# A change to a kernel

A Trainium2 kernel in Tile. Each change is traced through the code before it is run; then its result is given, and at the end why.

## The inputs

The reference program's inputs, by name, type and shape:

~~~text
L0_attn_x: float32 [4, 1024, 128]
L0_attn_time_decay: float32 [1, 1, 128]
L0_attn_time_first: float32 [1, 1, 128]
L0_attn_time_mix_k: float32 [1, 1, 128]
L0_attn_time_mix_v: float32 [1, 1, 128]
L0_attn_time_mix_r: float32 [1, 1, 128]
L0_attn_Wk: float32 [128, 128]
L0_attn_Wv: float32 [128, 128]
L0_attn_Wr: float32 [128, 128]
L0_attn_Wo: float32 [128, 128]
L0_ffn_w_gate: int32 [384, 128]
L0_ffn_w_up: int32 [384, 128]
L0_ffn_w_down: int32 [128, 384]
L1_attn_Wq: float32 [128, 128]
L1_attn_bq: float32 [128]
L1_attn_Wk: float32 [128, 128]
L1_attn_bk: float32 [128]
L1_attn_Wv: float32 [128, 128]
L1_attn_bv: float32 [128]
L1_attn_Wo: float32 [128, 128]
L1_attn_bo: float32 [128]
L1_ffn_ln_gamma: float32 [128]
L1_ffn_ln_beta: float32 [128]
L1_ffn_abel_w: float32 [128, 128]
L1_ffn_abel_b: float32 [128]
L1_ffn_moe_gate_w: float32 [128, 8]
L1_ffn_moe_gate_b: float32 [8]
L1_ffn_ew1: float32 [8, 128, 256]
L1_ffn_eb1: float32 [8, 256]
L1_ffn_ew2: float32 [8, 256, 128]
L1_ffn_eb2: float32 [8, 128]
L1_ffn_gens: float32 [3, 128, 128]
L1_ffn_gc_w: float32 [256, 1]
L1_ffn_gc_b: float32 [1]
~~~

## The kernel

This version passes the check below. Parts that the changes do not touch are left out, as marked.

~~~python
from contextlib import ExitStack
import numpy as np
import concourse.bacc as bacc
import concourse.bass as bass
import concourse.tile as tile
from concourse import mybir
from concourse._compat import with_exitstack
from concourse.bass_utils import run_bass_kernel_spmd
F32 = mybir.dt.float32
F32R = mybir.dt.float32r
BF16 = mybir.dt.bfloat16
I32 = mybir.dt.int32
U32 = mybir.dt.uint32
AF = mybir.ActivationFunctionType
ALU = mybir.AluOpType
AX = mybir.AxisListType
PSUM = bass.MemoryType.PSUM
P = 128
B, T, D = 4, 1024, 128
NT = T // P
HID = 384
NHB = HID // P
H, DH = 16, 8
E, EH = 8, 256
NROT = 3
NS = 2 * T // P + E - 1
NE = D + 2
WB = EH + 2 * NE + 2
WBT = WB + NE // 2
NSQ = 19
LN_EPS = 1e-5
FEPS = 1e-6
NEG = -1e38
SIGCAP = 35.0
CH = 512
NC = T // CH
TC = CH // P
MW = TC * NE
MB = 36
ORDER = None
OFFSETS = (0.0, 20.0, 40.0, 60.0, 5.0)
_C = {}
def _const_pack():
    cols = []
    pos = 0
    def add(name, a):
        nonlocal pos
        a = np.asarray(a, np.float32).reshape(P, -1)
        _C[name] = (pos, a.shape[1])
        pos += a.shape[1]
        cols.append(a)
    p = np.arange(P)
    add("ident", np.eye(P))
    add("tri", p[:, None] <= p[None, :])
    add("ones", np.ones((P, P)))
    add("mask32", (p[:, None] % 32) <= np.arange(32)[None, :])
    add("heads", (p[:, None] // DH) == np.arange(H)[None, :])
    add("smask", ((p[:, None] % 32) // DH) == (np.arange(32)[None, :] // DH))
    normal = np.arange(NT)[None, :] * P + p[:, None] + 1.0
    add("normal", normal)
    add("inormal", np.float32(1.0) / normal.astype(np.float32))
    add("ekey", np.broadcast_to(E - np.arange(E), (P, E)))
    add("mhalf", np.full((P, NT), -0.5))
    add("stri", p[:, None] < p[None, :])
    add("cap", np.broadcast_to(128.0 * np.arange(E), (P, E)))
    add("tidx", np.broadcast_to(np.arange(NS), (P, NS)))
    return np.concatenate(cols, axis=1)
_CONST = _const_pack()
@with_exitstack
def body(ctx, tc, ap, out):
    nc = tc.nc
    V, S, G, PE = nc.vector, nc.scalar, nc.gpsimd, nc.tensor
    cp = ctx.enter_context(tc.tile_pool(name="cp", bufs=1))
    wp = ctx.enter_context(tc.tile_pool(name="wp", bufs=1))
    sp = ctx.enter_context(tc.tile_pool(name="sp", bufs=2))
    ps = ctx.enter_context(tc.tile_pool(name="ps", bufs=2, space=PSUM))
    prep_ctx = ExitStack()
    pp_ = prep_ctx.enter_context(tc.tile_pool(name="pp", bufs=2))
    fp = []
    dp = ctx.enter_context(tc.tile_pool(name="dp", bufs=1, space=bass.MemoryType.DRAM))
    SPE = [mybir.EngineType.SP]
    def sb(shape, dt, tag, bufs=1):
        return sp.tile(shape, dt, tag=f"{tag}{cur[0]}", name=nm(tag), bufs=bufs)
    cnt = [0]
    def nm(s):
        cnt[0] += 1
        return f"{s}_{cnt[0]}"
    cur = [0]
    def mid(n, dt=F32):
        if cur[0] == B:
            return pp_.tile([P, MW], dt, tag="mx", name=nm(n), bufs=8)
        return sp.tile([P, MW], dt, tag="m", name=nm(n), bufs=MB)
    def pst(tag):
        return ps.tile([P, 512], F32, tag="q", name=nm(tag), bufs=8)
    cst = cp.tile([P, _CONST.shape[1]], F32, name="cst")
    x = cp.tile([P, B, NT, D], F32, name="x")
    xin = ap["x"].rearrange("b (t p) d -> p b t d", p=P)
    nc.sync.dma_start(x[:, 0], xin[:, 0])
    nc.scalar.dma_start(cst, ap["cst"])
    def C(name):
        o, n = _C[name]
        return cst[:, o:o + n]
    ident = C("ident")
    def load(name, shape, dt=F32, tag=None, eng=None):
        t = wp.tile(shape, dt, name=nm(name)) if tag is None else mid(name, dt)[:, :shape[1]]
        (eng or nc.sync).dma_start(t, ap[name])
        return t
    def split(src, shape, name):
        hi = wp.tile(shape, F32R, name=nm(name + "h"))
        lo = wp.tile(shape, F32R, name=nm(name + "l"))
        S.activation(hi, src, AF.Copy)
        V.tensor_tensor(lo, src, hi, ALU.subtract)
        return hi, lo
    def mm3(o, w, c0, c1, yh, yl, start=True, stop=True):
        wh, wl = w
        PE.matmul(o, wh[:, c0:c1], yh, start=start, stop=False)
        PE.matmul(o, wh[:, c0:c1], yl, start=False, stop=False)
        PE.matmul(o, wl[:, c0:c1], yh, start=False, stop=stop)
    def ffn0_weights():
# ... lines 120 to 128 left out
        wd = wp.tile([P, NHB, D], F32, name="wd")
# ... lines 130 to 135 left out
    def rwkv_weights():
        r = {}
        r["vec"] = vec = load("rvec", [P, 5])
        om = wp.tile([P, 3], F32, name="om")
        V.tensor_scalar(om, vec[:, 2:5], -1.0, 1.0, ALU.mult, ALU.add)
        wdec = wp.tile([P, 1], F32, name="wdec")
# ... lines 142 to 154 left out
    def bias_rows(dst, full, n):
        V.memset(dst, 0.0)
        res = full
        for i in range(3):
            piece = mid("brp", BF16)[:, :n]
            V.tensor_copy(piece, res)
            q = 32 * i
            V.tensor_copy(dst[q:q + 1, :], piece[q:q + 1, :])
            if i < 2:
                nxt = mid("brr")[:, :n]
                V.tensor_tensor(nxt, res, piece, ALU.subtract)
                res = nxt
    onesb = wp.tile([65, P], BF16, name="onesb")
    V.memset(onesb, 1.0)
    def flow_weights():
# ... lines 170 to 174 left out
        bkv = wp.tile([P, 2 * D], F32, name="fbkv")
# ... lines 176 to 179 left out
        r["bo"] = wp.tile([65, D], BF16, name="borow")
        bias_rows(r["bo"], bo, D)
        return r
    NA = D + E
    def expm_weights():
        A = mid("gens")[:, :NROT * D].rearrange("p (i d) -> p i d", d=D)
# ... lines 186 to 188 left out
        def tr(src):
            pt = pst("T")
            for i in range(NROT):
                PE.transpose(pt[:, i * D:(i + 1) * D], src[:, i, :], ident)
            dst = mid("xm_t")[:, :NROT * D].rearrange("p (i d) -> p i d", d=D)
            S.activation(dst, pt[:, :NROT * D].rearrange("p (i d) -> p i d", d=D), AF.Copy)
            return dst
        def mul(lt, r):
            pm = pst("C")
            for i in range(NROT):
                PE.matmul(pm[:, i * D:(i + 1) * D], lt[:, i, :], r[:, i, :], start=True, stop=True)
            return pm[:, :NROT * D].rearrange("p (i d) -> p i d", d=D)
        at = tr(a0)
# ... lines 202 to 217 left out
        F = mid("xm_f")[:, :NROT * D].rearrange("p (i d) -> p i d", d=D)
        V.tensor_tensor(F, a0, mul(a2t, h), ALU.add)
        for _ in range(NSQ):
# ... lines 221 to 223 left out
            F = F2
# ... lines 225 to 241 left out
    def moe_weights():
        r = {}
        R = yield from expm_weights()
        gb = load("lgb", [P, 2])
        gamma, beta = gb[:, 0:1], gb[:, 1:2]
        ag = load("agw", [P, NA], tag="agw")
# ... lines 248 to 250 left out
        bb = mid("bb")[:, :P]
        V.tensor_copy(bb, beta.to_broadcast([P, P]))
        pm = pst("C")
        PE.matmul(pm[:, :NA], bb, ag, start=True, stop=True)
        agb = mid("agb")[:, :NA]
        nc.sync.dma_start(agb, ap["agb"].partition_broadcast(P))
        V.tensor_tensor(agb, agb, pm[:, :NA], ALU.add)
        r["agb"] = wp.tile([65, NA], BF16, name="agrow")
        bias_rows(r["agb"], agb, NA)
        gca = wp.tile([P, D], F32, name="gca")
        nc.sync.dma_start(gca, ap["gca"].partition_broadcast(P))
        r["gca"] = gca
        gcb = wp.tile([P, 1], F32, name="gcb")
        nc.sync.dma_start(gcb, ap["gcb"].partition_broadcast(P))
        V.tensor_scalar(gcb, gcb, 0.5, None, ALU.mult)
        r["gcb"] = gcb
        b1 = load("eb1", [P, E * 2], tag="eb1")
        blob = dp.tile([E, P, WBT], F32, name="blob")
        for e in range(E):
            w12 = mid("ew12")[:, :2 * EH].rearrange("p (e h) -> p e h", h=EH)
            nc.sync.dma_start(w12[:, 0], ap["ew1"][:, e, :])
            nc.sync.dma_start(w12[:, 1], ap["ew2"][:, e, :])
            wb = pp_.tile([P, WBT], F32, tag="wbp", name=nm("wbp"), bufs=3)
            V.tensor_scalar(wb[:, :EH], w12[:, 0], gamma, None, ALU.mult)
            pw = pst("A")
            for k in range(2):
                PE.matmul(pw[:, k * NE:(k + 1) * NE], w12[:, 1, k * P:(k + 1) * P], R, start=True, stop=True)
                PE.matmul(pw[:, 2 * NE + k:2 * NE + k + 1], w12[:, 0, k * P:(k + 1) * P], beta, start=True, stop=True)
            S.activation(wb[:, EH:EH + 2 * NE], pw[:, :2 * NE], AF.Copy)
            V.tensor_tensor(wb[:, WB - 2:WB], b1[:, 2 * e:2 * e + 2], pw[:, 2 * NE:2 * NE + 2], ALU.add)
            nc.sync.dma_start(blob[e, :, :WB], wb[:, :WB])
            yield 1.5
        b2t = load("eb2", [P, E], tag="eb1")
        pm = pst("C")
        PE.matmul(pm[:E, :NE], b2t, R, start=True, stop=True)
        res = mid("b2r")[:E, :NE]
        V.tensor_copy(res, pm[:E, :NE])
        b2p = mid("b2p", BF16)[:E, :3 * NE].rearrange("e (i n) -> e i n", n=NE)
        for i in range(3):
            V.tensor_copy(b2p[:, i, :], res)
            if i < 2:
                nxt = mid("b2r")[:E, :NE]
                V.tensor_tensor(nxt, res, b2p[:, i, :], ALU.subtract)
                res = nxt
        nc.sync.dma_start(blob[:, 0:3, WB:], b2p.bitcast(F32))
        zt = mid("zt")[:, :WBT - WB]
        V.memset(zt, 0.0)
        for e in range(E):
            nc.sync.dma_start(blob[e, 3:, WB:], zt[:P - 3, :])
        r["blob"] = blob
        r["zbuf"] = [dp.tile([NS * P, D], F32, name=f"zbuf{b}") for b in range(B)]
        r["obuf"] = [dp.tile([NS * P, NE], F32, name=f"obuf{b}") for b in range(B)]
        zz = mid("zz")[:, :D]
        V.memset(zz, 0.0)
        for b in range(B):
            nc.sync.dma_start(r["zbuf"][b].rearrange("(n p) d -> p n d", p=P),
                              zz.unsqueeze(1).to_broadcast([P, NS, D]))
        r["stri"] = wp.tile([P, P], BF16, name="strib")
        V.tensor_copy(r["stri"], C("stri"))
        r["ones"] = wp.tile([P, P], BF16, name="onesbb")
        V.memset(r["ones"], 1.0)
        return r
    def stats(b, inner=False):
        st = sb([P, NT, 6], F32, "st")
        for t in range(NT):
            V.bn_stats(st[:, t, :], x[:, b, t, :])
        s = sb([P, 8, NT], F32, "lns")
        nmean, var, dl, rs = s[:, 0], s[:, 1], s[:, 2], s[:, 3]
        V.tensor_tensor(nmean, st[:, :, 1], st[:, :, 4], ALU.add)
        V.tensor_tensor(dl, st[:, :, 1], st[:, :, 4], ALU.subtract)
        V.tensor_scalar(nmean, nmean, -0.5, None, ALU.mult)
        V.tensor_tensor(var, st[:, :, 2], st[:, :, 5], ALU.add)
        V.tensor_tensor(dl, dl, dl, ALU.mult)
        V.tensor_scalar(dl, dl, 0.25, LN_EPS, ALU.mult, ALU.add)
        V.scalar_tensor_tensor(s[:, 4], var, 1.0 / D, dl, ALU.mult, ALU.add)
        G.tensor_tensor(rs, s[:, 4], C("mhalf"), ALU.pow)
        if not inner:
            return nmean, rs, None, None
        V.tensor_tensor(s[:, 5], rs, rs, ALU.mult)
        V.tensor_scalar(s[:, 6], s[:, 5], -LN_EPS, 1.0 + LN_EPS, ALU.mult, ALU.add)
        G.tensor_tensor(s[:, 7], s[:, 6], C("mhalf"), ALU.pow)
        V.tensor_tensor(s[:, 7], s[:, 7], rs, ALU.mult)
        sc = sb([P, 2, NT], F32, "lnx")
        V.tensor_scalar(sc[:, 0], rs, 0.5, 1.0, ALU.mult, ALU.add)
        V.scalar_tensor_tensor(sc[:, 1], rs, 0.5, nmean, ALU.mult, ALU.mult)
        return nmean, s[:, 7], sc[:, 0], sc[:, 1]
    def tok(n):
        return mid(n)[:, :CH].rearrange("p (t d) -> p t d", d=D)
    def norm_T(b, c, nmean, rs, yh, yl, eng):
        y = tok("y")
        for i in range(TC):
            t = TC * c + i
            eng.tensor_scalar(y[:, i, :], x[:, b, t, :], nmean[:, t:t + 1], rs[:, t:t + 1], ALU.add, ALU.mult)
        pt = pst("T")
        for i in range(TC):
            PE.transpose(pt[:, i * P:(i + 1) * P], y[:, i, :], ident)
        S.activation(yh, pt, AF.Copy)
        V.tensor_tensor(yl, pt, yh, ALU.subtract)
        return y
    def xchunk(b, c):
        return x[:, b, TC * c:TC * c + TC, :].rearrange("p t d -> p (t d)")
    def ffn0(b):
        nmean, rs, _, _ = stats(b)
        yield 1.0
        for c in range(NC):
            yh = mid("yh", F32R)[:, :CH]
            yl = mid("yl", F32R)[:, :CH]
            norm_T(b, c, nmean, rs, yh, yl, G)
            yield 0.5
            hid = []
            for hb in range(NHB):
                pg = pst("A")
                mm3(pg, fw["w_gate"], hb * P, hb * P + P, yh, yl)
                sg = mid("sg")[:, :CH]
                S.activation(sg, pg, AF.Silu, scale=1.0 / 127.0)
                pu = pst("F")
                mm3(pu, fw["w_up"], hb * P, hb * P + P, yh, yl)
                V.tensor_tensor(sg, sg, pu, ALU.mult)
                hid.append(sg)
                yield 1.3
            pc = pst("C")
            for t in range(TC):
                for hb in range(NHB):
                    PE.matmul(pc[:, t * P:(t + 1) * P], hid[hb][:, t * P:(t + 1) * P], fw["w_down"][:, hb, :],
                              start=hb == 0, stop=hb == NHB - 1)
            xs = xchunk(b, c)
            V.scalar_tensor_tensor(xs, pc, 0.5 / (127.0 * 127.0), xs, ALU.mult, ALU.add)
            yield 2.6
    def rwkv(b):
        rw = need("rw")
        nmean, rs, _, _ = stats(b)
# ... lines 382 to 385 left out
        for c in range(NC):
# ... lines 387 to 454 left out
            S.activation(r0, den, AF.Ln)
            S.activation(r0, r0, AF.Exp, scale=-1.0)
            V.scalar_tensor_tensor(den, den, -1.0, r0, ALU.mult, ALU.mult)
            V.scalar_tensor_tensor(r0, den, 2.0, r0, ALU.add, ALU.mult)
            V.tensor_tensor(e1, e1, r0, ALU.mult)
            pc = pst("C")
            for t in range(TC):
                PE.matmul(pc[:, t * P:(t + 1) * P], e1[:, t * P:(t + 1) * P], rw["rWo"], start=True, stop=True)
            xs = xchunk(b, c)
            V.tensor_tensor(xs, xs, pc, ALU.add)
            yield 2.0
    def moe(b, ff):
        mw = need("mw")
        nmean, rs, xs_s, xs_t = stats(b, inner=True)
        yield 1.0
        g = sb([P, 10, NT], F32, "gsm")
        m1, m2, w2, w1, gl, ga, gm, kmax = (g[:, i] for i in range(8))
        lg = sb([P, NT, E], F32, "lg")
        zs_, abs_ = [], []
        for c in range(NC):
            zh = mid("yh", F32R)[:, :CH]
            zl = mid("yl", F32R)[:, :CH]
            zs_.append(norm_T(b, c, nmean, rs, zh, zl, V))
            ab = tok("abel")
            abs_.append(ab)
            for t2 in range(TC // 2):
                pc = pst("C").rearrange("p (a n) -> p a n", a=2)
                t0 = TC * c + 2 * t2
                for i in range(2):
                    ts_ = slice((2 * t2 + i) * P, (2 * t2 + i + 1) * P)
                    o = pc[:, i, :NA]
                    PE.matmul(o, zh[:, ts_], mw["ag"][0], start=True, stop=False)
                    PE.matmul(o, zh[:, ts_], mw["ag"][1], start=False, stop=False)
                    PE.matmul(o, zl[:, ts_], mw["ag"][0], start=False, stop=False)
                    PE.matmul(o, onesb, mw["agb"], start=False, stop=True)
                V.tensor_copy(lg[:, t0:t0 + 2, :], pc[:, :, D:NA])
                S.activation(ab[:, 2 * t2:2 * t2 + 2, :], pc[:, :, :D], AF.Gelu)
                yield 0.8
        def bc(a):
            return a.unsqueeze(2).to_broadcast([P, NT, E])
        ek = C("ekey").unsqueeze(1).to_broadcast([P, NT, E])
        oh = sb([P, 2, NT, E], F32, "oh")
        for i, m in ((0, m1), (1, m2)):
            V.tensor_reduce(m, lg, AX.X, ALU.max)
            o = oh[:, i]
            V.tensor_tensor(o, lg, bc(m), ALU.is_equal)
            V.tensor_tensor(o, o, ek, ALU.mult)
            V.tensor_reduce(kmax, o, AX.X, ALU.max)
            V.tensor_tensor(o, o, bc(kmax), ALU.is_equal)
            if i == 0:
                V.scalar_tensor_tensor(lg, o, NEG, lg, ALU.mult, ALU.add)
        yield 1.5
        oa = sb([P, NT, E], BF16, "oa")
        V.tensor_tensor(oa, oh[:, 0], oh[:, 1], ALU.add)
        pc = pst("C")
        rk = pc[:, :NT * E].rearrange("p (t e) -> p t e", e=E)
        cn = pc[:, NT * E:NT * E + E]
        PE.matmul(rk, mw["stri"], oa, start=True, stop=False, skip_group_check=True)
        for t in range(NT - 1):
            PE.matmul(rk[:, t + 1:, :], mw["ones"], oa[:, t:t + 1, :].to_broadcast([P, NT - 1 - t, E]),
                      start=False, stop=t == NT - 2, skip_group_check=True)
        for t in range(NT):
            PE.matmul(cn, mw["ones"], oa[:, t, :], start=t == 0, stop=t == NT - 1, skip_group_check=True)
        cmp_ = sb([P, E, E], F32, "cmp")
        V.tensor_tensor(cmp_, cn.unsqueeze(2).to_broadcast([P, E, E]), C("cap").unsqueeze(1).to_broadcast([P, E, E]),
                        ALU.is_gt)
        nt = sb([P, 3, E], F32, "ntl")
        V.tensor_reduce(nt[:, 0], cmp_, AX.X, ALU.add)
        V.tensor_tensor_scan(nt[:, 1], C("ones")[:, :E], nt[:, 0], 0.0, ALU.mult, ALU.add)
        V.tensor_tensor(nt[:, 2], nt[:, 1], nt[:, 0], ALU.subtract)
        rks = sb([P, NT, E], F32, "rks")
        V.scalar_tensor_tensor(rks, nt[:, 2].unsqueeze(1).to_broadcast([P, NT, E]), float(P), rk, ALU.mult, ALU.add)
        sl = sb([P, 2, NT, E], F32, "sl")
        V.tensor_tensor(sl, oh, rks.unsqueeze(1).to_broadcast([P, 2, NT, E]), ALU.mult)
        slf = sb([P, 2, NT], F32, "slf")
        V.tensor_reduce(slf, sl, AX.X, ALU.add)
        sli = sb([P, 2, NT], I32, "sli")
        V.tensor_copy(sli, slf)
        tc_ = sb([P, NS, E], F32, "tcmp")
        V.tensor_tensor(tc_, nt[:, 1].unsqueeze(1).to_broadcast([P, NS, E]),
                        C("tidx").unsqueeze(2).to_broadcast([P, NS, E]), ALU.is_le)
        tef = sb([P, NS], F32, "tef")
        V.tensor_reduce(tef, tc_, AX.X, ALU.add)
        te = sb([P, NS], I32, "te")
        V.tensor_scalar(te, tef, float(E - 1), None, ALU.min)
        yield 1.5
        key = f"sc{ff}_{b}"
        zbuf, obuf = mw["zbuf"][b], mw["obuf"][b]
        for t in range(NT):
            for k in range(2):
                r = G.indirect_dma_start(out=zbuf[:, :],
                                         out_offset=bass.IndirectOffsetOnAxis(ap=sli[:, k, t:t + 1].bitcast(U32), axis=0),
                                         in_=zs_[t // TC][:, t % TC, :], in_offset=None)
                tc.declare_no_dep(r.ins, group=key, reason="the slots of different tokens differ")
                tc.add_to_no_dep_group(key, r.ins)
            if t % 2:
                yield 1.5
        V.tensor_tensor(w2, m2, m1, ALU.subtract)
        S.activation(w2, w2, AF.Tanh, scale=0.5)
        V.tensor_scalar(w1, w2, -0.5, 0.5, ALU.mult, ALU.add)
        V.tensor_scalar(w2, w2, 0.5, 0.5, ALU.mult, ALU.add)
        junk = sp.tile([P, D], F32, tag="junk", name=nm("junk"), bufs=1)
        for t in range(NT):
            V.scalar_tensor_tensor(junk, abs_[t // TC][:, t % TC, :], 1.0, mw["gca"], ALU.mult, ALU.mult,
                                   accum_out=gl[:, t:t + 1])
        yield 1.0
        zv = zbuf.rearrange("(n p) d -> p n d", p=P)
        ov = obuf.rearrange("(n p) d -> p n d", p=P)
        for n0 in range(0, NS, 4):
            nn = min(4, NS - n0)
            zs = tok("zs")
            nc.sync.dma_start(zs[:, :nn], zv[:, n0:n0 + nn, :])
            pt = pst("T")
            for i in range(nn):
                PE.transpose(pt[:, i * P:(i + 1) * P], zs[:, i, :], ident)
            zT = mid("zT")
            V.tensor_copy(zT[:, :nn * P], pt[:, :nn * P])
            osb = mid("osb").rearrange("p (n d) -> p n d", d=NE)
            for i0 in range(0, nn, 2):
                pc = pst("C").rearrange("p (a n) -> p a n", a=2)
                n2 = min(2, nn - i0)
                for i in range(n2):
                    n = n0 + i0 + i
                    ev = nc.values_load(te[0:1, n:n + 1], engines=SPE, min_val=0, max_val=E - 1,
                                        skip_runtime_bounds_check_because="clamped to the last expert on the chip")
                    wb = sp.tile([P, WBT], F32, tag="wbt", name=nm("wbt"), bufs=6)
                    nc.sync.dma_start(wb, mw["blob"][bass.ds(ev, 1), :, :].rearrange("a p n -> (a p) n"))
                    pa = pst("AF"[n % 2])
                    hh = sp.tile([P, 2, P], F32, tag="mh", name=nm("mh"), bufs=6)
                    for k in range(2):
                        PE.matmul(pa[:, k * P:(k + 1) * P], wb[:, k * P:(k + 1) * P],
                                  zT[:, (i0 + i) * P:(i0 + i + 1) * P], start=True, stop=True)
                        S.activation(hh[:, k], pa[:, k * P:(k + 1) * P], AF.Gelu, bias=wb[:, WB - 2 + k:WB - 1 + k])
                    for k in range(2):
                        PE.matmul(pc[:, i, :NE], hh[:, k], wb[:, EH + k * NE:EH + (k + 1) * NE], start=k == 0, stop=False)
                    PE.matmul(pc[:, i, :NE], mw["ones"][0:3, :], wb[0:3, WB:].bitcast(BF16), start=False, stop=True)
                    yield 1.1
                V.tensor_copy(osb[:, i0:i0 + n2, :], pc[:, :n2, :NE])
            nc.sync.dma_start(ov[:, n0:n0 + nn, :], osb[:, :nn])
        eo = {}
        for c in range(NC):
            for k in range(2):
                eo[k, c] = e_ = mid("eo").rearrange("p (t d) -> p t d", d=NE)
                for i in range(TC):
                    t = TC * c + i
                    G.indirect_dma_start(out=e_[:, i, :], out_offset=None, in_=obuf[:, :],
                                         in_offset=bass.IndirectOffsetOnAxis(ap=sli[:, k, t:t + 1].bitcast(U32), axis=0))
                yield 2.0
        for c in range(NC):
            ts_ = slice(TC * c, TC * c + TC)
            for k, w in ((0, w1), (1, w2)):
                V.tensor_tensor(kmax[:, ts_], eo[k, c][:, :, D], w[:, ts_], ALU.mult)
                V.tensor_tensor(gl[:, ts_], gl[:, ts_], kmax[:, ts_], ALU.add)
            S.activation(gl[:, ts_], gl[:, ts_], AF.Tanh, scale=0.5, bias=mw["gcb"])
            V.tensor_scalar(ga[:, ts_], gl[:, ts_], -0.25, 0.25, ALU.mult, ALU.add)
            V.tensor_scalar(gm[:, ts_], gl[:, ts_], 0.25, 0.25, ALU.mult, ALU.add)
            V.tensor_tensor(w1[:, ts_], w1[:, ts_], gm[:, ts_], ALU.mult)
            V.tensor_tensor(w2[:, ts_], w2[:, ts_], gm[:, ts_], ALU.mult)
            for i in range(TC):
                t = TC * c + i
                xt = x[:, b, t, :]
                S.activation(xt, xt, AF.Identity, scale=xs_s[:, t:t + 1], bias=xs_t[:, t:t + 1])
                V.scalar_tensor_tensor(xt, abs_[c][:, i, :], ga[:, t:t + 1], xt, ALU.mult, ALU.add)
                V.scalar_tensor_tensor(xt, eo[0, c][:, i, :D], w1[:, t:t + 1], xt, ALU.mult, ALU.add)
                V.scalar_tensor_tensor(xt, eo[1, c][:, i, :D], w2[:, t:t + 1], xt, ALU.mult, ALU.add)
            yield 2.0
    qexp = []
    def flow(b):
        aw = need("aw")
        nmean, rs, _, _ = stats(b)
        yield 1.0
        ones = C("ones")[:, 0:1].to_broadcast([P, CH])
        m32 = C("mask32").unsqueeze(1).to_broadcast([P, 8, 32])
        car = sb([P, 4], F32, "fcar")
        cs_prev = st_prev = None
        def dots(a, c2):
            pc = pst("C")
            o = pc[:, :2 * TC * H].rearrange("p (s t h) -> p s t h", s=2, h=H)
            for s_, src in ((0, a), (1, c2)):
                for t in range(TC):
                    PE.matmul(o[:, s_, t, :], src[:, t * P:(t + 1) * P], C("heads"), start=True, stop=True)
            return o
        def widen(src):
            wd = mid("fwd")[:, :CH]
            S.activation(wd.rearrange("p (a d) -> p a d", d=DH),
                         src.rearrange("p t h -> p (t h)").unsqueeze(2).to_broadcast([P, TC * H, DH]), AF.Copy)
            pt = pst("T")
            for i in range(TC):
                PE.transpose(pt[:, i * P:(i + 1) * P], wd[:, i * P:(i + 1) * P], ident)
            return pt
        def scan(dst, src, j, c):
            V.tensor_tensor_scan(dst, ones, src, FEPS if c == 0 else car[:, j:j + 1], ALU.mult, ALU.add)
            if c < NC - 1:
                V.tensor_copy(car[:, j:j + 1], dst[:, CH - 1:CH])
        for c in range(NC):
# ... lines 650 to 760 left out
            for t0 in range(0, TC, 2):
# ... lines 762 to 784 left out
                osb = fp[0].tile([P, 4, CH // 2], F32, tag=f"fosb{b}", name=nm("fosb"), bufs=1)
# ... lines 786 to 820 left out
    def prep():
        done["rw"] = rwkv_weights()
        yield 2.0
        done["mw"] = yield from moe_weights()
        done["aw"] = flow_weights()
        prep_ctx.close()
        fp.append(ctx.enter_context(tc.tile_pool(name="fp", bufs=1)))
        for i in range(B):
            qexp.append(fp[0].tile([P, 4, CH // 2], F32, name=f"qexp{i}"))
            G.memset(qexp[i], 0.0)
        yield 2.0
    prep_g = prep()
    def need(n):
        me = cur[0]
        cur[0] = B
        while n not in done:
            next(prep_g)
        cur[0] = me
        return done[n]
    xo = out.rearrange("b (t p) d -> p b t d", p=P)
    def stream(b):
        yield from ffn0(b)
        yield from rwkv(b)
        yield from ffn0(b)
        yield from moe(b, 0)
        yield from flow(b)
        yield from moe(b, 1)
        nc.sync.dma_start(xo[:, b], x[:, b])
    gens = [stream(b) for b in range(B)] + [prep_g]
    live = {i: OFFSETS[i] for i in range(B + 1)}
    todo = list(ORDER or ())
    while live:
        i = todo.pop(0) if todo else min(live, key=live.get)
        if i not in live:
            continue
        cur[0] = i
        try:
            live[i] += next(gens[i])
        except StopIteration:
            del live[i]
def kernel(**inputs):
    a = {n: np.asarray(v) for n, v in inputs.items()}
    f = {
        "x": a["L0_attn_x"],
        "cst": _CONST,
        "w_gate": a["L0_ffn_w_gate"].T,
        "w_up": a["L0_ffn_w_up"].T,
        "w_down": a["L0_ffn_w_down"].T.reshape(NHB, P, D).transpose(1, 0, 2),
        "rvec": np.stack([a["L0_attn_time_" + n].reshape(-1) for n in ("decay", "first", "mix_k", "mix_v", "mix_r")], 1),
        "rWk": a["L0_attn_Wk"].T,
        "rWv": a["L0_attn_Wv"].T,
        "rWr": a["L0_attn_Wr"].T,
        "rWo": a["L0_attn_Wo"].T,
        "fWqkv": np.concatenate([a["L1_attn_W" + n] for n in "qkv"], 1),
        "fWo": a["L1_attn_Wo"],
        "fbqk": np.stack([a["L1_attn_bq"], a["L1_attn_bk"]], 1),
        "fbkv": np.concatenate([a["L1_attn_bk"], a["L1_attn_bv"]]),
        "fbo": a["L1_attn_bo"],
        "lgb": np.stack([a["L1_ffn_ln_gamma"], a["L1_ffn_ln_beta"]], 1),
        "agw": np.concatenate([a["L1_ffn_abel_w"], a["L1_ffn_moe_gate_w"]], 1),
        "agb": np.concatenate([a["L1_ffn_abel_b"], a["L1_ffn_moe_gate_b"]]),
        "ew1": a["L1_ffn_ew1"].transpose(1, 0, 2),
        "eb1": a["L1_ffn_eb1"].reshape(E * 2, P).T,
        "ew2": a["L1_ffn_ew2"].transpose(2, 0, 1),
        "eb2": a["L1_ffn_eb2"].T,
        "gens": a["L1_ffn_gens"].transpose(1, 0, 2),
        "gcm": a["L1_ffn_gc_w"].reshape(2, D).T,
        "gca": a["L1_ffn_gc_w"].reshape(2, D)[0],
        "gcb": a["L1_ffn_gc_b"],
    }
    nc = bacc.Bacc("TRN2", target_bir_lowering=False, num_devices=1)
    arrays, ap = {}, {}
    for n, v in f.items():
        v = np.ascontiguousarray(v)
        arrays["in_" + n] = v
        ap[n] = nc.dram_tensor("in_" + n, v.shape, mybir.dt.from_np(v.dtype), kind="ExternalInput").ap()
    out = nc.dram_tensor("out", (B, T, D), F32, kind="ExternalOutput").ap()
    with tile.TileContext(nc) as tc:
        body(tc, ap, out)
    r = run_bass_kernel_spmd(nc, [arrays], core_ids=[0])
    return r.results[0]["out"]
~~~

## The check

Each version is built for the chip and then run in the instruction-level simulator with its race detector on. The run must end, and the outputs must be finite and agree with the reference within bounds. A version can fail by a data race, a semaphore race, a deadlock, NaN or inf, wrong values, a read of memory that it has not written, or a refusal by the build. The simulator fills memory that was never written with NaN and refuses most reads of bytes that still belong to an earlier tile. Tile gives a tile its slot at its first write; tiles of one tag take their slots in the order in which the code first writes them, while other ready work may be reordered; a deadlock over slots is found when the kernel is built.

## Change 1, to the kernel above

~~~diff
--- before.py
+++ after.py
@@ -23,10 +23,11 @@
 H, DH = 16, 8
 E, EH = 8, 256
 NROT = 3
-NS = 2 * T // P + E - 1
+B2 = 2
+NT2 = B2 * NT
+NS = 2 * NT2 + E - 1
 NE = D + 2
 WB = EH + 2 * NE + 2
-WBT = WB + NE // 2
 NSQ = 19
 LN_EPS = 1e-5
 FEPS = 1e-6
@@ -36,9 +37,10 @@
 NC = T // CH
 TC = CH // P
 MW = TC * NE
-MB = 36
-ORDER = None
-OFFSETS = (0.0, 20.0, 40.0, 60.0, 5.0)
+MB = 18
+QB = 4
+LAG = 4.0
+OFFSETS = (0.0, 40.0, 0.0)
 _C = {}
 def _const_pack():
     cols = []
@@ -62,7 +64,8 @@
     add("ekey", np.broadcast_to(E - np.arange(E), (P, E)))
     add("mhalf", np.full((P, NT), -0.5))
     add("stri", p[:, None] < p[None, :])
-    add("cap", np.broadcast_to(128.0 * np.arange(E), (P, E)))
+    add("cap", np.broadcast_to(128.0 * np.arange(NT2), (P, NT2)))
+    add("emod", p % E)
     add("tidx", np.broadcast_to(np.arange(NS), (P, NS)))
     return np.concatenate(cols, axis=1)
 _CONST = _const_pack()
@@ -79,19 +82,33 @@
     fp = []
     dp = ctx.enter_context(tc.tile_pool(name="dp", bufs=1, space=bass.MemoryType.DRAM))
     SPE = [mybir.EngineType.SP]
-    def sb(shape, dt, tag, bufs=1):
-        return sp.tile(shape, dt, tag=f"{tag}{cur[0]}", name=nm(tag), bufs=bufs)
     cnt = [0]
+    cur = [0]
     def nm(s):
         cnt[0] += 1
         return f"{s}_{cnt[0]}"
-    cur = [0]
+    def sb(shape, dt, tag, bufs=1):
+        return sp.tile(shape, dt, tag=f"{tag}{cur[0]}", name=nm(tag), bufs=bufs)
+    def sbp(shape, dt, tag, bufs=1):
+        return sp.tile(shape, dt, tag=f"{tag}p{cur[0] // B2}", name=nm(tag), bufs=bufs)
     def mid(n, dt=F32):
         if cur[0] == B:
             return pp_.tile([P, MW], dt, tag="mx", name=nm(n), bufs=8)
-        return sp.tile([P, MW], dt, tag="m", name=nm(n), bufs=MB)
+        return sp.tile([P, MW], dt, tag=f"m{cur[0] // B2}", name=nm(n), bufs=MB)
     def pst(tag):
-        return ps.tile([P, 512], F32, tag="q", name=nm(tag), bufs=8)
+        return ps.tile([P, 512], F32, tag=f"q{cur[0] % B // B2}", name=nm(tag), bufs=QB)
+    def weave(subs, lag):
+        subs = [[i * lag, b, g] for i, (b, g) in enumerate(subs)]
+        while subs:
+            e_ = min(subs, key=lambda v: v[:2])
+            cur[0] = e_[1]
+            try:
+                c_ = next(e_[2])
+            except StopIteration:
+                subs.remove(e_)
+                continue
+            e_[0] += c_
+            yield c_
     cst = cp.tile([P, _CONST.shape[1]], F32, name="cst")
     x = cp.tile([P, B, NT, D], F32, name="x")
     xin = ap["x"].rearrange("b (t p) d -> p b t d", p=P)
@@ -265,12 +282,12 @@
         V.tensor_scalar(gcb, gcb, 0.5, None, ALU.mult)
         r["gcb"] = gcb
         b1 = load("eb1", [P, E * 2], tag="eb1")
-        blob = dp.tile([E, P, WBT], F32, name="blob")
+        blob = dp.tile([E, P, WB], F32, name="blob")
         for e in range(E):
             w12 = mid("ew12")[:, :2 * EH].rearrange("p (e h) -> p e h", h=EH)
             nc.sync.dma_start(w12[:, 0], ap["ew1"][:, e, :])
             nc.sync.dma_start(w12[:, 1], ap["ew2"][:, e, :])
-            wb = pp_.tile([P, WBT], F32, tag="wbp", name=nm("wbp"), bufs=3)
+            wb = pp_.tile([P, WB], F32, tag="wbp", name=nm("wbp"), bufs=3)
             V.tensor_scalar(wb[:, :EH], w12[:, 0], gamma, None, ALU.mult)
             pw = pst("A")
             for k in range(2):
@@ -278,33 +295,29 @@
                 PE.matmul(pw[:, 2 * NE + k:2 * NE + k + 1], w12[:, 0, k * P:(k + 1) * P], beta, start=True, stop=True)
             S.activation(wb[:, EH:EH + 2 * NE], pw[:, :2 * NE], AF.Copy)
             V.tensor_tensor(wb[:, WB - 2:WB], b1[:, 2 * e:2 * e + 2], pw[:, 2 * NE:2 * NE + 2], ALU.add)
-            nc.sync.dma_start(blob[e, :, :WB], wb[:, :WB])
+            nc.sync.dma_start(blob[e], wb)
             yield 1.5
         b2t = load("eb2", [P, E], tag="eb1")
         pm = pst("C")
         PE.matmul(pm[:E, :NE], b2t, R, start=True, stop=True)
         res = mid("b2r")[:E, :NE]
         V.tensor_copy(res, pm[:E, :NE])
-        b2p = mid("b2p", BF16)[:E, :3 * NE].rearrange("e (i n) -> e i n", n=NE)
+        r["b2"] = wp.tile([2 * 32 + E, NE], BF16, name="b2p")
+        V.memset(r["b2"], 0.0)
         for i in range(3):
-            V.tensor_copy(b2p[:, i, :], res)
+            piece = r["b2"][32 * i:32 * i + E, :]
+            V.tensor_copy(piece, res)
             if i < 2:
                 nxt = mid("b2r")[:E, :NE]
-                V.tensor_tensor(nxt, res, b2p[:, i, :], ALU.subtract)
+                V.tensor_tensor(nxt, res, piece, ALU.subtract)
                 res = nxt
-        nc.sync.dma_start(blob[:, 0:3, WB:], b2p.bitcast(F32))
-        zt = mid("zt")[:, :WBT - WB]
-        V.memset(zt, 0.0)
-        for e in range(E):
-            nc.sync.dma_start(blob[e, 3:, WB:], zt[:P - 3, :])
         r["blob"] = blob
-        r["zbuf"] = [dp.tile([NS * P, D], F32, name=f"zbuf{b}") for b in range(B)]
-        r["obuf"] = [dp.tile([NS * P, NE], F32, name=f"obuf{b}") for b in range(B)]
+        r["zbuf"] = [dp.tile([NS * P, D], F32, name=f"zbuf{i}") for i in range(B // B2)]
+        r["obuf"] = [dp.tile([NS * P, NE], F32, name=f"obuf{i}") for i in range(B // B2)]
         zz = mid("zz")[:, :D]
         V.memset(zz, 0.0)
-        for b in range(B):
-            nc.sync.dma_start(r["zbuf"][b].rearrange("(n p) d -> p n d", p=P),
-                              zz.unsqueeze(1).to_broadcast([P, NS, D]))
+        for z_ in r["zbuf"]:
+            nc.sync.dma_start(z_.rearrange("(n p) d -> p n d", p=P), zz.unsqueeze(1).to_broadcast([P, NS, D]))
         r["stri"] = wp.tile([P, P], BF16, name="strib")
         V.tensor_copy(r["stri"], C("stri"))
         r["ones"] = wp.tile([P, P], BF16, name="onesbb")
@@ -463,37 +476,43 @@
             xs = xchunk(b, c)
             V.tensor_tensor(xs, xs, pc, ALU.add)
             yield 2.0
-    def moe(b, ff):
+    def moe(p_, ff):
         mw = need("mw")
-        nmean, rs, xs_s, xs_t = stats(b, inner=True)
-        yield 1.0
-        g = sb([P, 10, NT], F32, "gsm")
+        bs = range(B2 * p_, B2 * p_ + B2)
+        g = sbp([P, 8, NT2], F32, "gsm")
         m1, m2, w2, w1, gl, ga, gm, kmax = (g[:, i] for i in range(8))
-        lg = sb([P, NT, E], F32, "lg")
-        zs_, abs_ = [], []
-        for c in range(NC):
-            zh = mid("yh", F32R)[:, :CH]
-            zl = mid("yl", F32R)[:, :CH]
-            zs_.append(norm_T(b, c, nmean, rs, zh, zl, V))
-            ab = tok("abel")
-            abs_.append(ab)
-            for t2 in range(TC // 2):
-                pc = pst("C").rearrange("p (a n) -> p a n", a=2)
-                t0 = TC * c + 2 * t2
-                for i in range(2):
-                    ts_ = slice((2 * t2 + i) * P, (2 * t2 + i + 1) * P)
-                    o = pc[:, i, :NA]
-                    PE.matmul(o, zh[:, ts_], mw["ag"][0], start=True, stop=False)
-                    PE.matmul(o, zh[:, ts_], mw["ag"][1], start=False, stop=False)
-                    PE.matmul(o, zl[:, ts_], mw["ag"][0], start=False, stop=False)
-                    PE.matmul(o, onesb, mw["agb"], start=False, stop=True)
-                V.tensor_copy(lg[:, t0:t0 + 2, :], pc[:, :, D:NA])
-                S.activation(ab[:, 2 * t2:2 * t2 + 2, :], pc[:, :, :D], AF.Gelu)
-                yield 0.8
+        lg = sbp([P, NT2, E], F32, "lg")
+        zs_, abs_, xst = {}, {}, {}
+        junk = sbp([P, D], F32, "junk")
+        def gate(b):
+            j0 = b % B2 * NT
+            nmean, rs, *xst[b] = stats(b, inner=True)
+            yield 1.0
+            for c in range(NC):
+                zh = mid("yh", F32R)[:, :CH]
+                zl = mid("yl", F32R)[:, :CH]
+                zs_[b, c] = norm_T(b, c, nmean, rs, zh, zl, V)
+                yield 0.7
+                abs_[b, c] = ab = tok("abel")
+                for t2 in range(TC // 2):
+                    pc = pst("C").rearrange("p (a n) -> p a n", a=2)
+                    t0 = j0 + TC * c + 2 * t2
+                    for i in range(2):
+                        ts_ = slice((2 * t2 + i) * P, (2 * t2 + i + 1) * P)
+                        o = pc[:, i, :NA]
+                        PE.matmul(o, zh[:, ts_], mw["ag"][0], start=True, stop=False)
+                        PE.matmul(o, zh[:, ts_], mw["ag"][1], start=False, stop=False)
+                        PE.matmul(o, zl[:, ts_], mw["ag"][0], start=False, stop=False)
+                        PE.matmul(o, onesb, mw["agb"], start=False, stop=True)
+                    V.tensor_copy(lg[:, t0:t0 + 2, :], pc[:, :, D:NA])
+                    S.activation(ab[:, 2 * t2:2 * t2 + 2, :], pc[:, :, :D], AF.Gelu)
+                    yield 0.8
+        yield from weave([(b, gate(b)) for b in bs], LAG)
+        cur[0] = B2 * p_
         def bc(a):
-            return a.unsqueeze(2).to_broadcast([P, NT, E])
-        ek = C("ekey").unsqueeze(1).to_broadcast([P, NT, E])
-        oh = sb([P, 2, NT, E], F32, "oh")
+            return a.unsqueeze(2).to_broadcast([P, NT2, E])
+        ek = C("ekey").unsqueeze(1).to_broadcast([P, NT2, E])
+        oh = sbp([P, 2, NT2, E], F32, "oh")
         for i, m in ((0, m1), (1, m2)):
             V.tensor_reduce(m, lg, AX.X, ALU.max)
             o = oh[:, i]
@@ -503,61 +522,64 @@
             V.tensor_tensor(o, o, bc(kmax), ALU.is_equal)
             if i == 0:
                 V.scalar_tensor_tensor(lg, o, NEG, lg, ALU.mult, ALU.add)
-        yield 1.5
-        oa = sb([P, NT, E], BF16, "oa")
+        yield 2.0
+        oa = sbp([P, NT2, E], BF16, "oa")
         V.tensor_tensor(oa, oh[:, 0], oh[:, 1], ALU.add)
         pc = pst("C")
-        rk = pc[:, :NT * E].rearrange("p (t e) -> p t e", e=E)
-        cn = pc[:, NT * E:NT * E + E]
+        rk = pc[:, :NT2 * E].rearrange("p (t e) -> p t e", e=E)
+        cn = pc[:, NT2 * E:NT2 * E + E]
         PE.matmul(rk, mw["stri"], oa, start=True, stop=False, skip_group_check=True)
-        for t in range(NT - 1):
-            PE.matmul(rk[:, t + 1:, :], mw["ones"], oa[:, t:t + 1, :].to_broadcast([P, NT - 1 - t, E]),
-                      start=False, stop=t == NT - 2, skip_group_check=True)
-        for t in range(NT):
-            PE.matmul(cn, mw["ones"], oa[:, t, :], start=t == 0, stop=t == NT - 1, skip_group_check=True)
-        cmp_ = sb([P, E, E], F32, "cmp")
-        V.tensor_tensor(cmp_, cn.unsqueeze(2).to_broadcast([P, E, E]), C("cap").unsqueeze(1).to_broadcast([P, E, E]),
-                        ALU.is_gt)
-        nt = sb([P, 3, E], F32, "ntl")
+        for t in range(NT2 - 1):
+            PE.matmul(rk[:, t + 1:, :], mw["ones"], oa[:, t:t + 1, :].to_broadcast([P, NT2 - 1 - t, E]),
+                      start=False, stop=t == NT2 - 2, skip_group_check=True)
+        for t in range(NT2):
+            PE.matmul(cn, mw["ones"], oa[:, t, :], start=t == 0, stop=t == NT2 - 1, skip_group_check=True)
+        cmp_ = sbp([P, E, NT2], F32, "cmp")
+        V.tensor_tensor(cmp_, cn.unsqueeze(2).to_broadcast([P, E, NT2]),
+                        C("cap").unsqueeze(1).to_broadcast([P, E, NT2]), ALU.is_gt)
+        nt = sbp([P, 3, E], F32, "ntl")
         V.tensor_reduce(nt[:, 0], cmp_, AX.X, ALU.add)
         V.tensor_tensor_scan(nt[:, 1], C("ones")[:, :E], nt[:, 0], 0.0, ALU.mult, ALU.add)
         V.tensor_tensor(nt[:, 2], nt[:, 1], nt[:, 0], ALU.subtract)
-        rks = sb([P, NT, E], F32, "rks")
-        V.scalar_tensor_tensor(rks, nt[:, 2].unsqueeze(1).to_broadcast([P, NT, E]), float(P), rk, ALU.mult, ALU.add)
-        sl = sb([P, 2, NT, E], F32, "sl")
-        V.tensor_tensor(sl, oh, rks.unsqueeze(1).to_broadcast([P, 2, NT, E]), ALU.mult)
-        slf = sb([P, 2, NT], F32, "slf")
-        V.tensor_reduce(slf, sl, AX.X, ALU.add)
-        sli = sb([P, 2, NT], I32, "sli")
+        rks = sbp([P, NT2, E], F32, "rks")
+        V.scalar_tensor_tensor(rks, nt[:, 2].unsqueeze(1).to_broadcast([P, NT2, E]), float(P), rk, ALU.mult, ALU.add)
+        V.tensor_tensor(oh, oh, rks.unsqueeze(1).to_broadcast([P, 2, NT2, E]), ALU.mult)
+        slf = sbp([P, 2, NT2], F32, "slf")
+        V.tensor_reduce(slf, oh, AX.X, ALU.add)
+        sli = sbp([P, 2, NT2], I32, "sli")
         V.tensor_copy(sli, slf)
-        tc_ = sb([P, NS, E], F32, "tcmp")
+        yield 2.0
+        key = f"sc{ff}_{p_}"
+        zbuf, obuf = mw["zbuf"][p_], mw["obuf"][p_]
+        for b in bs:
+            for t in range(NT):
+                for k in range(2):
+                    j = b % B2 * NT + t
+                    r = G.indirect_dma_start(out=zbuf[:, :],
+                                             out_offset=bass.IndirectOffsetOnAxis(ap=sli[:, k, j:j + 1].bitcast(U32), axis=0),
+                                             in_=zs_[b, t // TC][:, t % TC, :], in_offset=None)
+                    tc.declare_no_dep(r.ins, group=key, reason="the slots of different tokens differ")
+                    tc.add_to_no_dep_group(key, r.ins)
+                yield 2.0
+        tc_ = sbp([P, NS, E], F32, "tcmp")
         V.tensor_tensor(tc_, nt[:, 1].unsqueeze(1).to_broadcast([P, NS, E]),
                         C("tidx").unsqueeze(2).to_broadcast([P, NS, E]), ALU.is_le)
-        tef = sb([P, NS], F32, "tef")
+        tef = sbp([P, NS], F32, "tef")
         V.tensor_reduce(tef, tc_, AX.X, ALU.add)
-        te = sb([P, NS], I32, "te")
-        V.tensor_scalar(te, tef, float(E - 1), None, ALU.min)
-        yield 1.5
-        key = f"sc{ff}_{b}"
-        zbuf, obuf = mw["zbuf"][b], mw["obuf"][b]
-        for t in range(NT):
-            for k in range(2):
-                r = G.indirect_dma_start(out=zbuf[:, :],
-                                         out_offset=bass.IndirectOffsetOnAxis(ap=sli[:, k, t:t + 1].bitcast(U32), axis=0),
-                                         in_=zs_[t // TC][:, t % TC, :], in_offset=None)
-                tc.declare_no_dep(r.ins, group=key, reason="the slots of different tokens differ")
-                tc.add_to_no_dep_group(key, r.ins)
-            if t % 2:
-                yield 1.5
+        V.tensor_scalar(tef, tef, float(E - 1), None, ALU.min)
+        te = sbp([P, NS], I32, "te")
+        V.tensor_copy(te, tef)
+        toh = sbp([P, NS], BF16, "toh")
+        V.tensor_scalar(toh, tef, C("emod"), None, ALU.is_equal)
         V.tensor_tensor(w2, m2, m1, ALU.subtract)
         S.activation(w2, w2, AF.Tanh, scale=0.5)
         V.tensor_scalar(w1, w2, -0.5, 0.5, ALU.mult, ALU.add)
         V.tensor_scalar(w2, w2, 0.5, 0.5, ALU.mult, ALU.add)
-        junk = sp.tile([P, D], F32, tag="junk", name=nm("junk"), bufs=1)
-        for t in range(NT):
-            V.scalar_tensor_tensor(junk, abs_[t // TC][:, t % TC, :], 1.0, mw["gca"], ALU.mult, ALU.mult,
-                                   accum_out=gl[:, t:t + 1])
-        yield 1.0
+        for b in bs:
+            for t in range(NT):
+                V.scalar_tensor_tensor(junk, abs_[b, t // TC][:, t % TC, :], 1.0, mw["gca"], ALU.mult, ALU.mult,
+                                       accum_out=gl[:, b % B2 * NT + t:b % B2 * NT + t + 1])
+        yield 2.0
         zv = zbuf.rearrange("(n p) d -> p n d", p=P)
         ov = obuf.rearrange("(n p) d -> p n d", p=P)
         for n0 in range(0, NS, 4):
@@ -569,55 +591,67 @@
                 PE.transpose(pt[:, i * P:(i + 1) * P], zs[:, i, :], ident)
             zT = mid("zT")
             V.tensor_copy(zT[:, :nn * P], pt[:, :nn * P])
+            yield 1.0
             osb = mid("osb").rearrange("p (n d) -> p n d", d=NE)
             for i0 in range(0, nn, 2):
-                pc = pst("C").rearrange("p (a n) -> p a n", a=2)
                 n2 = min(2, nn - i0)
+                pa = pst("A").rearrange("p (n k m) -> p n k m", n=2, k=2)
+                wbs = []
+                hh = sbp([P, 2, 2, P], F32, "mh", 2)
                 for i in range(n2):
                     n = n0 + i0 + i
                     ev = nc.values_load(te[0:1, n:n + 1], engines=SPE, min_val=0, max_val=E - 1,
                                         skip_runtime_bounds_check_because="clamped to the last expert on the chip")
-                    wb = sp.tile([P, WBT], F32, tag="wbt", name=nm("wbt"), bufs=6)
+                    wb = sbp([P, WB], F32, "wbt", 3)
                     nc.sync.dma_start(wb, mw["blob"][bass.ds(ev, 1), :, :].rearrange("a p n -> (a p) n"))
-                    pa = pst("AF"[n % 2])
-                    hh = sp.tile([P, 2, P], F32, tag="mh", name=nm("mh"), bufs=6)
+                    wbs.append(wb)
                     for k in range(2):
-                        PE.matmul(pa[:, k * P:(k + 1) * P], wb[:, k * P:(k + 1) * P],
+                        PE.matmul(pa[:, i, k], wb[:, k * P:(k + 1) * P],
                                   zT[:, (i0 + i) * P:(i0 + i + 1) * P], start=True, stop=True)
-                        S.activation(hh[:, k], pa[:, k * P:(k + 1) * P], AF.Gelu, bias=wb[:, WB - 2 + k:WB - 1 + k])
+                        S.activation(hh[:, i, k], pa[:, i, k], AF.Gelu, bias=wb[:, WB - 2 + k:WB - 1 + k])
+                yield 1.0
+                pc = pst("C").rearrange("p (a n) -> p a n", a=2)
+                for i, wb in enumerate(wbs):
+                    n = n0 + i0 + i
                     for k in range(2):
-                        PE.matmul(pc[:, i, :NE], hh[:, k], wb[:, EH + k * NE:EH + (k + 1) * NE], start=k == 0, stop=False)
-                    PE.matmul(pc[:, i, :NE], mw["ones"][0:3, :], wb[0:3, WB:].bitcast(BF16), start=False, stop=True)
-                    yield 1.1
+                        PE.matmul(pc[:, i, :NE], hh[:, i, k], wb[:, EH + k * NE:EH + (k + 1) * NE], start=k == 0, stop=False)
+                    PE.matmul(pc[:, i, :NE], toh[:2 * 32 + E, n:n + 1].to_broadcast([2 * 32 + E, P]), mw["b2"],
+                              start=False, stop=True)
                 V.tensor_copy(osb[:, i0:i0 + n2, :], pc[:, :n2, :NE])
+                yield 1.0
             nc.sync.dma_start(ov[:, n0:n0 + nn, :], osb[:, :nn])
-        eo = {}
-        for c in range(NC):
-            for k in range(2):
-                eo[k, c] = e_ = mid("eo").rearrange("p (t d) -> p t d", d=NE)
+        def combine(b):
+            for c in range(NC):
+                j0 = b % B2 * NT + TC * c
+                ts_ = slice(j0, j0 + TC)
+                eo = []
+                for k in range(2):
+                    e_ = mid("eo").rearrange("p (t d) -> p t d", d=NE)
+                    eo.append(e_)
+                    for i in range(TC):
+                        G.indirect_dma_start(out=e_[:, i, :], out_offset=None, in_=obuf[:, :],
+                                             in_offset=bass.IndirectOffsetOnAxis(ap=sli[:, k, j0 + i:j0 + i + 1].bitcast(U32), axis=0))
+                    yield 4.0
+                for e_, w in zip(eo, (w1, w2)):
+                    V.tensor_tensor(kmax[:, ts_], e_[:, :, D], w[:, ts_], ALU.mult)
+                    V.tensor_tensor(gl[:, ts_], gl[:, ts_], kmax[:, ts_], ALU.add)
+                S.activation(gl[:, ts_], gl[:, ts_], AF.Tanh, scale=0.5, bias=mw["gcb"])
+                V.tensor_scalar(ga[:, ts_], gl[:, ts_], -0.25, 0.25, ALU.mult, ALU.add)
+                V.tensor_scalar(gm[:, ts_], gl[:, ts_], 0.25, 0.25, ALU.mult, ALU.add)
+                V.tensor_tensor(w1[:, ts_], w1[:, ts_], gm[:, ts_], ALU.mult)
+                V.tensor_tensor(w2[:, ts_], w2[:, ts_], gm[:, ts_], ALU.mult)
+                xs_s, xs_t = xst[b]
                 for i in range(TC):
-                    t = TC * c + i
-                    G.indirect_dma_start(out=e_[:, i, :], out_offset=None, in_=obuf[:, :],
-                                         in_offset=bass.IndirectOffsetOnAxis(ap=sli[:, k, t:t + 1].bitcast(U32), axis=0))
+                    t, j = TC * c + i, j0 + i
+                    xt = x[:, b, t, :]
+                    S.activation(xt, xt, AF.Identity, scale=xs_s[:, t:t + 1], bias=xs_t[:, t:t + 1])
+                    V.scalar_tensor_tensor(xt, abs_[b, c][:, i, :], ga[:, j:j + 1], xt, ALU.mult, ALU.add)
+                    V.scalar_tensor_tensor(xt, eo[0][:, i, :D], w1[:, j:j + 1], xt, ALU.mult, ALU.add)
+                    V.scalar_tensor_tensor(xt, eo[1][:, i, :D], w2[:, j:j + 1], xt, ALU.mult, ALU.add)
                 yield 2.0
-        for c in range(NC):
-            ts_ = slice(TC * c, TC * c + TC)
-            for k, w in ((0, w1), (1, w2)):
-                V.tensor_tensor(kmax[:, ts_], eo[k, c][:, :, D], w[:, ts_], ALU.mult)
-                V.tensor_tensor(gl[:, ts_], gl[:, ts_], kmax[:, ts_], ALU.add)
-            S.activation(gl[:, ts_], gl[:, ts_], AF.Tanh, scale=0.5, bias=mw["gcb"])
-            V.tensor_scalar(ga[:, ts_], gl[:, ts_], -0.25, 0.25, ALU.mult, ALU.add)
-            V.tensor_scalar(gm[:, ts_], gl[:, ts_], 0.25, 0.25, ALU.mult, ALU.add)
-            V.tensor_tensor(w1[:, ts_], w1[:, ts_], gm[:, ts_], ALU.mult)
-            V.tensor_tensor(w2[:, ts_], w2[:, ts_], gm[:, ts_], ALU.mult)
-            for i in range(TC):
-                t = TC * c + i
-                xt = x[:, b, t, :]
-                S.activation(xt, xt, AF.Identity, scale=xs_s[:, t:t + 1], bias=xs_t[:, t:t + 1])
-                V.scalar_tensor_tensor(xt, abs_[c][:, i, :], ga[:, t:t + 1], xt, ALU.mult, ALU.add)
-                V.scalar_tensor_tensor(xt, eo[0, c][:, i, :D], w1[:, t:t + 1], xt, ALU.mult, ALU.add)
-                V.scalar_tensor_tensor(xt, eo[1, c][:, i, :D], w2[:, t:t + 1], xt, ALU.mult, ALU.add)
-            yield 2.0
+        for b in bs:
+            cur[0] = b
+            yield from combine(b)
     qexp = []
     def flow(b):
         aw = need("aw")
@@ -838,22 +872,22 @@
         cur[0] = me
         return done[n]
     xo = out.rearrange("b (t p) d -> p b t d", p=P)
-    def stream(b):
-        yield from ffn0(b)
-        yield from rwkv(b)
-        yield from ffn0(b)
-        yield from moe(b, 0)
-        yield from flow(b)
-        yield from moe(b, 1)
-        nc.sync.dma_start(xo[:, b], x[:, b])
-    gens = [stream(b) for b in range(B)] + [prep_g]
-    live = {i: OFFSETS[i] for i in range(B + 1)}
-    todo = list(ORDER or ())
+    def stream(p_):
+        bs = range(B2 * p_, B2 * p_ + B2)
+        for f in (ffn0, rwkv, ffn0):
+            yield from weave([(b, f(b)) for b in bs], LAG)
+        yield from moe(p_, 0)
+        yield from weave([(b, flow(b)) for b in bs], LAG)
+        yield from moe(p_, 1)
+        for b in bs:
+            nc.sync.dma_start(xo[:, b], x[:, b])
+    NP = B // B2
+    gens = [stream(p_) for p_ in range(NP)] + [prep_g]
+    live = dict(enumerate(OFFSETS))
     while live:
-        i = todo.pop(0) if todo else min(live, key=live.get)
-        if i not in live:
-            continue
-        cur[0] = i
+        i = min(live, key=live.get)
+        if i == NP:
+            cur[0] = B
         try:
             live[i] += next(gens[i])
         except StopIteration:
~~~

### Trace

1. The hunks in order.
 - Constants: `NS = 2 * NT2 + E - 1` = 39, `MB = 18`, `QB = 4`, offsets (0, 40, 0), no `ORDER`.
 - Const pack: `cap` becomes 16 wide, `emod` is new.
 - Helpers: `sbp` tags by `cur[0] // B2`, `mid` uses `m0`/`m1`, `pst` uses `q0`/`q1`, `weave` is new.
 - Prep: `blob` loses its bias tail; a bf16 SBUF tile `b2` of 72 rows replaces it; `zbuf`/`obuf` are per pair.
 - `moe` runs per pair, with `gate` and `combine` sub-generators; `toh` is new; `mh` holds two tiles.
 - Streams: one per pair. The main loop sets `cur[0]` only for prep.

2. Sizes. PSUM: 2 tags of 4 slots is 8 banks, as before. `m`: 2 × 18 = 36 slots, as before. `wbt`: 2 × 3 against 6. `mh`: 2 × 2 × 2 KiB = 8 KiB against 6 KiB. `tcmp` is 39·8·4 = 1248 B for two pairs against 736 B for four streams. Growth is small, so no space sum is needed.

3. Routing indices. 2048 tokens × 2 choices over 8 experts need at most 32 + 7 = 39 tiles, which is `NS`. `cap` with 16 steps covers counts up to 2048: at 2048 exactly, 0 to 1920 are exceeded, which gives 16 tiles. `rk` uses 128 columns and `cn` 8, both in one bank. `rk` closes its accumulation before `cn` starts, so the bit clear by `cn` hurts nothing.

4. New bias matmul. Rows 32i+e of `b2` hold piece i of expert e, and `V.memset(r["b2"], 0.0)` fills the gaps. `emod` is p % 8, and 32 % 8 = 0, so row 32i+e of `toh` is one when the tile's expert is e. The product over 72 rows adds the three pieces. Both operands are BF16. Values close.

5. The residue loop in prep. At i = 0, `piece = r["b2"][32 * i:32 * i + E, :]` starts at partition 0, beside `res` at 0. At i = 1, `V.tensor_tensor(nxt, res, piece, ALU.subtract)` reads `res` from partition 0 and `piece` from partition 32. Is that legal? The Trainium skill's VectorE page says that the compiler back end refuses a `tensor_tensor` whose two SBUF inputs start at different partitions (NCC_IBIR297), and that the chip can hang behind one. `bias_rows` keeps its subtraction on equal partitions and copies rows separately. This is a real risk, but the refusal belongs to the back end, after Tile has scheduled; Tile itself admits such an instruction and orders later ones.

6. Who sets `cur[0]`? The removed loop had `cur[0] = i` before each `next`. The new one has only `if i == NP: cur[0] = B`. `weave` sets `cur[0] = e_[1]` before each step, so woven phases are safe. `need` restores `me`. In `moe`, `cur[0] = B2 * p_` is run once after the gate weave, then the body does `yield 2.0` and goes on. Is `cur[0]` still its own after that yield? Nothing re-sets it. If the other pair has run meanwhile, the value is that pair's.

7. Do the pairs interleave there? Each starts from its offset and adds equal costs, so pair 1 enters `moe(1, 0)` about 40 after pair 0 enters `moe(0, 0)` at T. By costs, one `moe` is: gates 2·(1 + 2·(0.7 + 1.6)) = 11.2, then 2 + 2, scatters 16·2 = 32, then 2, experts about 10 groups of 5 = 50, combine 2·2·10 = 40. So `moe(0)` spans about T to T+139. Before T+40, pair 1 is in woven phases and writes 2 or 3 into `cur[0]`; `moe(0)` then resumes with that value.

8. Tags that follow. `g`, `lg`, `junk` and `oh` are made under the right value. After the first mid-body yield, if pair 1 stepped between, `oa`, `cmp`, `ntl`, `rks`, `slf`, `sli` of `moe(0)` take tags ending `p1`. Whether pair 1 stepped at that one yield depends on the costs. By the scatter loop, 16 yields later, it certainly has, so `tcmp`, `tef`, `te`, `toh` of `moe(0)` carry `p1`, and its `zs`, `zT`, `osb` use `m1`.

9. `moe(1)` sets `cur[0] = 2` at about T+51. `moe(0)` is in its experts and never sets the value, so it stays 2. Near T+89 `moe(1)` makes its own `te` and `toh`, again with tag `p1`, `bufs=1`. `moe(0)` leaves its experts near T+100, so its `toh` still has unissued matmuls in the code that follows. Does sharing one slot alone stop anything? No: the new `toh` simply waits for the release of the old one, provided that the old one's remaining readers can proceed.

10. Can they proceed? From about T+91 both bodies allocate from `m1`, in alternating code order. `osb` of `moe(1)` is first written by `V.tensor_copy(osb[:, i0:i0 + n2, :], pc[:, :n2, :NE])`, whose `pc` needs the new `toh`. The new `toh` waits for the last matmul of `moe(0)` on the old `toh`. That matmul needs later `zs`, `zT` tiles of `moe(0)`, which take `m1` after that `osb`. Tiles of one tag get their slots in code order, so those tiles wait for `osb` of `moe(1)`. The chain closes on itself, whatever number of slots is free.

11. If `sli` of `moe(0)` also took `p1`, a cycle comes sooner. `sli` of `moe(1)` waits for the gathers in `combine` of pair 0; the scatters, and hence `zs` of `moe(1)`, wait for that `sli`; and later `zs` tiles of `moe(0)` queue behind that `zs` in `m1`. Its `obuf` rows, and so its gathers, need them.

12. Does `combine` relieve it? `cur[0] = b` is set once per batch, and the yields inside leave `moe(1)` running with value 0. It then allocates `zs` in `m0` ahead of later `eo` tiles of pair 0. This adds crossings of the same kind.

13. Remaining places. `V.tensor_copy(te, tef)` reads a clamped `tef`; `zbuf` is zeroed in prep; `kmax` and `gl` slices are per chunk. Scatters of one pair go to distinct slots, so the no-dependence group holds. `rks` is folded into `oh` in place with identical access patterns, after its last other reader `oa`. No data race appears.

14. Weighing. The lost `cur[0]` crosses pair tags, and overlapping expert phases then form a slot cycle, which Tile meets while building the schedule. By the VectorE page, the mismatched partitions of step 5 would be refused later, in the back end, or earlier only if an operand check of the builder rejects them at once. The forecast is a deadlock over slots, with a build refusal as the second candidate.

Verdict before the run: it deadlocks (chance of passing: 6 in 100).

### Result

The version deadlocked.

~~~text
DeadlockException: Deadlock detected!
Tile toh_805_3848 (needed by I-3849, InstTensorScalarPtr from kernel.py::573) is waiting for a slot of tag 'tohp1' of pool 'sp' (bufs=1); all of that tag's slots are held by toh_672_3076.
Tile sli_704_3282 (needed by I-3283, InstTensorCopy from kernel.py::550) is waiting for a slot of tag 'slip1' of pool 'sp' (bufs=1); all of that tag's slots are held by sli_593_2604.
Tile wbt_822_3933 (needed by I-3934, InstDMACopy from kernel.py::606) is waiting for a slot of tag 'wbtp1' of pool 'sp' (bufs=3); all of that tag's slots are held by wbt_816_3903, wbt_817_3912, wbt_821_3924.
If the tiles on a line above must be live at the same time, raise bufs= for their tag or give some of them another tag.
  line 932, in kernel: with tile.TileContext(nc) as tc:
~~~

## Trying a fix

Steps 6, 8 and 11 found it: `moe` of pair 0 resumes with pair 1's `cur[0]`, so `toh_805` waits for `toh_672` (`tohp1`), `sli_704` for `sli_593` (`slip1`), and `wbt_822` for three `wbtp1` tiles. The patch also mends step 5's subtraction across partitions.

~~~diff
--- before.py
+++ after.py
@@ -306,6 +306,7 @@
         V.memset(r["b2"], 0.0)
         for i in range(3):
-            piece = r["b2"][32 * i:32 * i + E, :]
+            piece = mid("b2c", BF16)[:E, :NE]
             V.tensor_copy(piece, res)
+            V.tensor_copy(r["b2"][32 * i:32 * i + E, :], piece)
             if i < 2:
                 nxt = mid("b2r")[:E, :NE]
@@ -887,6 +888,5 @@
     while live:
         i = min(live, key=live.get)
-        if i == NP:
-            cur[0] = B
+        cur[0] = B2 * i
         try:
             live[i] += next(gens[i])
~~~

Every resumed `moe` body now finds its own pair number; `weave` still picks the batch, and prep gets `B2 * NP` = 4 = `B`. Pair tags no longer cross. The residue inputs both start at partition 0, for three short `mx` tiles. What stays open is whether 18 `m` slots and 4 PSUM slots serve two woven streams in the left-out rwkv and flow lines, and values; the message named neither tag, so a pass is likely. Chance of passing: 82 in 100.

The patched version passed the check.

The pass confirms that restoring the pair number before each resume cures the slot cycle; both pairs still overlap. Nothing is given up but three small copies, and the three short tiles they fill, more in prep's loop than writing the pieces straight into `b2`. The `b2c` hunk was not tested alone, so this run does not prove it, and the patched version was not run on a chip. The forecast's open question over `m` and PSUM slots was settled by the pass.

## Why change 1 failed

The deciding rule follows from the code and the way Tile gives out slots: a tag's slot is freed only after its tile's last use, and here the tag comes from state that does not survive a yield. Before the change the main loop ran `cur[0] = i` before every `next`, so each stream resumed with its own number.

On a chip. The build stops while the instructions are being ordered, so no program exists and nothing reaches a chip.

The trace in hindsight. Steps 6, 8 and 11 decided it. The message settles step 8's doubt: the tag of `sli` had crossed too, so step 11's wait of `sli` on `sli` is reported. Neither step 10's `osb` link nor step 11's `zs` link in `m1` appears in the message; the printed third link is `wbtp1`.

Step 9's "Near T+89" is about two late: 40 + 11.2 + 2 + 2 + 32 puts the new `toh` at T+87.2. Step 10's "about T+91" is T+89.2. Neither alters the finding.

Step 5's `tensor_tensor` on partitions 0 and 32 did not stop the first run before the slots were ordered, so the builder had admitted it. The patched version no longer has it.

To carry over. When generators that allocate tiles share a mutable variable that selects the tag, check after every yield who restores it, especially where a change removes the scheduler's assignment before `next`.
